# A change to a kernel

A Trainium2 kernel in raw Bass. Each change is traced through the code before it is run; then its result is given, and at the end why.

## The inputs

From the reference program:

~~~python
kernel_name = 'mk_decoder_preln_d1_seqx_r8_83f4bb'
~~~

The reference program's inputs, by name, type and shape:

~~~text
x: float32 [64, 64, 128]
ctx_768: float32 [64, 64, 96]
L0_attn_key: float32 [4, 256, 128]
L0_attn_value: float32 [4, 256, 128]
L0_attn_in_proj_weight: float32 [384, 128]
L0_attn_out_proj_weight: float32 [128, 128]
L0_xattn_Wq: float32 [128, 128]
L0_xattn_bq: float32 [128]
L0_xattn_Wk: float32 [96, 128]
L0_xattn_bk: float32 [128]
L0_xattn_Wv: float32 [96, 128]
L0_xattn_bv: float32 [128]
L0_xattn_W1: float32 [128, 256]
L0_xattn_b1: float32 [256]
L0_xattn_W2: float32 [256, 128]
L0_xattn_b2: float32 [128]
L0_ffn_wq: float32 [128, 128]
L0_ffn_wk: float32 [128, 128]
L0_ffn_wv: float32 [128, 128]
L0_ffn_wo: float32 [128, 128]
L0_ffn_w_router: float32 [128, 8]
L0_ffn_wg: float32 [8, 128, 384]
L0_ffn_wu: float32 [8, 128, 384]
L0_ffn_wd: float32 [8, 384, 128]
L0_ffn_g1: float32 [128]
L0_ffn_g2: float32 [128]
~~~

## The kernel

This version passes the check below. Parts that the changes do not touch are left out, as marked.

~~~python
from contextlib import ExitStack
import numpy as np
import concourse.bass as bass
from concourse import mybir
F32 = mybir.dt.float32
BF16 = mybir.dt.bfloat16
I32 = mybir.dt.int32
U32 = mybir.dt.uint32
ALU = mybir.AluOpType
ACT = mybir.ActivationFunctionType
AX = mybir.AxisListType
P = 128
BATCH, SEQ, E, CE = 64, 64, 128, 96
HEADS, D = 16, 8
TOKENS = BATCH * SEQ
TILE, SUB = 512, 4
TILES = TOKENS // TILE
SUBS = TOKENS // P
EXPERTS, HIDDEN = 8, 384
# ... lines 20 to 23 left out
VW = HEADS * (D + 1)
PAD = 48
JOBS = 6
ITERS = TILES // 2
C_ID, C_ROT, C_LOW, C_COS, C_SIN, C_MASK, C_IOTA, C_BLK = 0, 128, 256, 384, 448, 512, 576, 584
C_ALL = C_BLK + BLOCKS
N_LOADS = 23
EXPORT = 3 * 16
def constants():
    c = np.zeros((P, C_ALL), np.float32)
    c[:, C_ID:C_ID + P] = np.eye(P)
    half = D // 2
    for o in range(P):
        d = o % D
        if d < half:
            c[o + half, C_ROT + o] = -1.0
        else:
            c[o - half, C_ROT + o] = 1.0
    c[:, C_LOW:C_LOW + P] = np.triu(np.ones((P, P)), 1)
    inv = 1.0 / 10000.0 ** (np.arange(0, D, 2, dtype=np.float32) / D)
    freqs = np.einsum("i,j->ij", np.arange(SEQ, dtype=np.float32), inv)
    emb = np.concatenate([freqs, freqs], axis=-1)
    c[:, C_COS:C_COS + SEQ] = np.tile(np.cos(emb).T, (HEADS, 1))
    c[:, C_SIN:C_SIN + SEQ] = np.tile(np.sin(emb).T, (HEADS, 1))
    q, k = np.arange(P)[:, None] % SEQ, np.arange(SEQ)[None, :]
    c[:, C_MASK:C_MASK + SEQ] = np.where(k > q, -1e30, 0.0)
# ... lines 50 to 71 stand in the diff
    return (j % JOBS) // 2
def wait(eng, sem, value):
    if not (isinstance(value, int) and value <= 0):
        eng.wait_ge(sem, value)
def build(nc, a, out):
    with ExitStack() as ctx:
        _build(nc, ctx, a, out)
def _build(nc, ctx, a, out):
    def sb(name, shape, dt=F32):
        return ctx.enter_context(nc.sbuf_tensor(name, shape, dt))
    def sem(name):
        return ctx.enter_context(nc.semaphore(name))
# ... lines 84 to 101 left out
    xin = [sb(f"xin{r}", [P, SUB, E]) for r in range(2)]
    cin = [sb(f"cin{r}", [P, SUB, CE]) for r in range(2)]
    xres = [sb(f"xres{r}", [P, SUB, E]) for r in range(2)]
    fres = [sb(f"fres{r}", [P, SUB, E]) for r in range(2)]
    xh = sb("xh", [P, SUB, E])
    hn = sb("hn", [P, SUB, E])
    hres = sb("hres", [P, SUB, E])
    base = sb("base", [P, SUB, E])
    lgs = sb("lgs", [P, SUB, EXPERTS])
    stats = sb("stats", [P, SUB, 6])
    mv = sb("mv", [P, SUB, 2])
    rstd = sb("rstd", [P, SUB])
    rboth = sb("rboth", [P, SUB])
    pt = sb("pt", [P, 4, SUB])
    xT = sb("xT", [P, TILE])
    cT = sb("cT", [CE, TILE])
    oT = sb("oT", [P, TILE])
    h1T = sb("h1T", [P, 2, TILE])
    hT = sb("hT", [P, TILE])
    rope = sb("rope", [P, 2, TILE])
    qT = [sb(f"qT{r}", [P, TILE]) for r in range(2)]
    kS = [sb(f"kS{r}", [P, TILE]) for r in range(2)]
    kbd = [sb(f"kbd{r}", [P, HEADS, TILE]) for r in range(2)]
    vbd = [sb(f"vbd{r}", [P, (2 * SUB + 1) * VW]) for r in range(2)]
# ... lines 126 to 132 stand in the diff
    zrow = sb("zrow", [P, E])
    turn = sb("turn", [P, 1])
    big = EXPERTS * SUBS
    route = kbd[1][:].rearrange("p h t -> p (h t)")
    spare = kbd[0][:].rearrange("p h t -> p (h t)")
    def grid(k):
        return route[:, k * big:(k + 1) * big].rearrange("p (s e) -> p s e", e=EXPERTS)
# ... lines 140 to 152 left out
    def spare_pair(at, n):
        return [spare[:, at + r * n:at + (r + 1) * n] for r in range(2)]
# ... lines 155 to 160 left out
    hn_all = route[:, 16 * big:].rearrange("p (s e) -> p s e", e=E)
    hn_dram = nc.dram_tensor("hn_dram", [P, SUBS, E], F32).ap()
    base_dram = nc.dram_tensor("base_dram", [P, SUBS, E], F32).ap()
    xs_dram = nc.dram_tensor("xs_dram", [BLOCKS * P, E], F32).ap()
# ... lines 165 to 172 stand in the diff
    pool_const = sem("pool_const")
    const_ready = sem("const_ready")
    setup_filled = sem("setup_filled")
    setup_drained = sem("setup_drained")
    x_loaded = [sem(f"x_loaded{r}") for r in range(2)]
    ctx_loaded = [sem(f"ctx_loaded{r}") for r in range(2)]
    kbd_loaded = [sem(f"kbd_loaded{r}") for r in range(2)]
    scores_ready = sem("scores_ready")
    rmax_ready = sem("rmax_ready")
    centered = sem("centered")
# ... lines 183 to 199 stand in the diff
    sel_ready = sem("sel_ready")
    ranks_ready = sem("ranks_ready")
    gap_ready = sem("gap_ready")
    weight_ready = sem("weight_ready")
# ... lines 204 to 220 left out
    def steps_before(i, j):
        return 4 + i * sum(steps.values()) + sum(steps[x] for x in range(1, j))
    def pair_no(i, j, p):
        return i * (JOBS * SUB) + j * SUB + p
    def tile_no(i, j):
        return 2 * i + 2 * (j // JOBS) + j % 2
    def tile_turn(i, j):
        return i + j // JOBS
    def job_turn(i, j):
        return 3 * i + j // 2
    def norm_index(i, j, which):
        if which == "pre":
            return j + 1 if isinstance(i, int) and i == 0 and j <= 1 else norms_before(i, j - 1) + 1
# ... lines 234 to 244 stand in the diff
        slot(0, 0)
        with eng.Fori(0, ITERS - 1) as i:
            for j in range(1, JOBS + 1):
# ... lines 248 to 265 stand in the diff
        def step(ins):
            n[0] += 1
            ins.then_inc(dve_chain, 1)
            dve.wait_ge(dve_chain, n[0])
        iota = const[:, C_IOTA:C_IOTA + EXPERTS].unsqueeze(1).broadcast_to([P, SUBS, EXPERTS])
        def wide(x):
            return x.unsqueeze(2).broadcast_to([P, SUBS, EXPERTS])
        dve.wait_ge(exported, EXPORT * (TILES + 1))
        for src, top, idx, oh in ((lg_all[:], top0, idx0, oh0), (second, top1, idx1, oh1)):
            step(V.reduce_max(top, src, AX.X))
            step(V.tensor_tensor(less, src, wide(top), ALU.is_lt))
# ... lines 277 to 281 left out
        V.tensor_tensor(sel3, oh0, oh1, ALU.add).then_inc(sel_ready, 1)
# ... lines 283 to 287 left out
        src, dst = scan0, scan1
        for k in (1, 2, 4, 8, 16):
            V.tensor_copy(dst[:, 0:k, :], src[:, 0:k, :])
            step(V.tensor_tensor(dst[:, k:, :], src[:, k:, :], src[:, 0:SUBS - k, :], ALU.add))
            src, dst = dst, src
# ... lines 293 to 314 left out
        V.tensor_scalar(expert_of[:], past_sum, float(EXPERTS - 1), None, ALU.min).then_inc(pos_ready, 1)
# ... lines 316 to 342 left out
    def experts_sp(sp):
        sp.wait_ge(scattered, 16 * 2 * SUBS)
# ... lines 345 to 348 left out
        def load(j, r):
            sp.dma_start(xb[r], one(xs_b, j)).then_inc(xb_loaded[r], 16)
        load(0, 0)
        load(1, 1)
        def step(j, r):
            if there(j + 2):
                sp.wait_ge(xbT_filled, j + 1)
                load(j + 2, r)
            if there(j - 1):
                sp.wait_ge(y_copied, j)
                sp.dma_start(one(ys_b, j - 1), yb[1 - r]).then_inc(ys_stored[1 - r], 16)
        blocks(sp, step)
        sp.wait_ge(y_copied, BLOCKS)
        sp.dma_start(one(ys_b, BLOCKS - 1), yb[(BLOCKS - 1) % 2]).then_inc(ys_stored[(BLOCKS - 1) % 2], 16)
        sp.dma_start(hn_all, base_dram).then_inc(base_loaded, 16)
        for t in range(TILES):
            sp.wait_ge(summed, (t + 1) * SUB)
            sp.dma_start(out_t[t], hn_all[:, t * SUB:(t + 1) * SUB, :]).then_inc(stored, 16)
        sp.wait_ge(stored, 16 * TILES)
    def experts_pe(pe):
# ... lines 369 to 372 left out
        def expert(j):
            at = expert_of[0:1, j:j + 1] if isinstance(j, int) else expert_of[0:1, bass.ds(j, 1)]
            return pe.value_load(at, min_val=0, max_val=EXPERTS - 1)
        def rows_T(j, r, half):
            pe.wait_ge(xb_loaded[r], half * 16 + 16)
            wait(pe, xbT_copied, j)
            nc.tensor.transpose(x_bank, xb[r], ident).then_inc(xbT_filled, 1)
        def gate_up(j, r):
            pe.wait_ge(xbT_copied, j + 1)
            wait(pe, h_ready, j - 1)
# ... lines 383 to 387 left out
        def hidden_T(j, r):
            pe.wait_ge(h_ready, j + 1)
            wait(pe, hbT_copied, j - 1)
# ... lines 391 to 393 left out
        def down(j, r):
            pe.wait_ge(hbT_copied, j + 1)
            wait(pe, y_copied, j)
# ... lines 397 to 416 left out
    def experts_act(act):
        def rows_out(j, r):
            act.wait_ge(xbT_filled, j + 1)
            wait(act, gu_filled, j - 1)
# ... lines 421 to 423 left out
        def step(j, r):
            act.wait_ge(gu_filled, j + 1)
            wait(act, h_ready, j - 1)
# ... lines 427 to 430 left out
            wait(act, y_filled, j - 1)
            nc.scalar.activation(hbT[r], h_bank[r], ACT.Copy, scale=0.5).then_inc(hbT_copied, 1)
        blocks(act, step)
    def experts_dve(dve):
        V = nc.vector
        def copy_y(j, r, half):
            dve.wait_ge(y_filled, j + 1)
            wait(dve, ys_stored[r], half * 16)
            V.tensor_scalar(yb[r], y_bank, 1.0, None, ALU.mult).then_inc(y_copied, 1)
        def step(j, r):
            dve.wait_ge(tanh_ready, j + 1)
            V.scalar_tensor_tensor(th[r], th[r], 1.0, g_bank[r], ALU.add, ALU.mult).then_inc(gated, 1)
            wait(dve, hbT_filled, j - 1)
            dve.wait_ge(gated, j + 1)
            V.tensor_tensor(hh[r], th[r], u_bank[r], ALU.mult).then_inc(h_ready, 1)
# ... lines 446 to 460 left out
        V = nc.vector
# ... lines 462 to 481 left out
    def _(sp):
        def load_tile(t, r):
            sp.dma_start(xin[r][:], dyn(x_t, t)).then_inc(x_loaded[r], 16)
            sp.dma_start(cin[r][:], dyn(c_t, t)).then_inc(ctx_loaded[r], 16)
# ... lines 486 to 499 left out
        assert len(loads) == N_LOADS
        for dst, src in loads:
            sp.dma_start(dst, src).then_inc(weights_loaded, 16)
        load_tile(0, 0)
        load_tile(1, 1)
        gu = w_gu[:].rearrange("p (e k h) -> p e k h", e=EXPERTS, k=2)
        sp.dma_start(gu[:, :, 0, :], a["L0_ffn_wg"].rearrange("x p h -> p x h")).then_inc(gate_up_loaded, 16)
        sp.dma_start(gu[:, :, 1, :], a["L0_ffn_wu"].rearrange("x p h -> p x h")).then_inc(gate_up_loaded, 16)
        wd_v = w_d[:].rearrange("p c (x e) -> p c x e", x=EXPERTS)
        for c in range(HC):
            sp.dma_start(wd_v[:, c], a["L0_ffn_wd"][:, c * P:(c + 1) * P, :].rearrange("x p e -> p x e"))\
# ... lines 511 to 517 stand in the diff
            t = tile_no(i, j)
            wait(sp, export_ready, t + 1)
            sl = slice(t * SUB, t * SUB + SUB) if isinstance(t, int) else bass.ds(t * SUB, SUB)
            sp.dma_start(hn_dram[:, sl, :], hn[:]).then_inc(exported, 16)
            sp.dma_start(base_dram[:, sl, :], base[:]).then_inc(exported, 16)
            sp.dma_start(lg_all[:, sl, :], lgs[:]).then_inc(exported, 16)
        sp.wait_ge(pool_const, 1)
        sp.sem_inc(exported, EXPORT)
        sp.dma_start(xs_dram.rearrange("(b p) e -> p b e", p=P),
                     zrow[:].unsqueeze(1).broadcast_to([P, BLOCKS, E])).then_inc(xs_cleared, 16)
# ... lines 528 to 534 stand in the diff
            if j in (5, 6):
                export(i, j - 1)
        walk(sp, slot)
        export(ITERS - 1, JOBS - 1)
        sp.wait_ge(exported, EXPORT * (TILES + 1))
        sp.wait_ge(scores_ready, TILES * 3 * SUB)
        sp.dma_start(hn_all, hn_dram).then_inc(hn_loaded, 16)
        experts_sp(sp)
    @block.tensor
    def _(pe):
        mm = nc.tensor.matmul
        def setup():
            pe.wait_ge(weights_loaded, 16 * N_LOADS)
            for k in range(4):
                last = nc.tensor.transpose(ps_g[:, k * P:(k + 1) * P], raw[:, k, :], ident)
# ... lines 550 to 552 left out
            for k in range(2):
                last = nc.tensor.transpose(ps_g[:, k * P:(k + 1) * P], w_f[:, k, :], ident)
            last.then_inc(setup_filled, 1)
            pe.wait_ge(setup_drained, 2)
            for k in range(2):
                last = mm(ps_g[:, k * P:(k + 1) * P], rawT[:, k, :], const[:, C_ROT:C_ROT + P],
# ... lines 559 to 595 stand in the diff
                    last = mm(ps_g[:, s * P:(s + 1) * P], oT[:, s * P:(s + 1) * P], w, start=True, stop=True)
            elif name in ("h0", "h1"):
                k = int(name[1])
                last = mm(ps_g[:], w1[:, k * P:(k + 1) * P], oT[:], start=True, stop=True)
            elif name == "ff":
                for s in range(SUB):
                    for k in range(2):
                        last = mm(ps_g[:, s * P:(s + 1) * P], h1T[:, k, s * P:(s + 1) * P], w2[:, k, :],
                                  start=(k == 0), stop=(k == 1))
            elif name == "lg":
                for s in range(SUB):
                    last = mm(ps_g[:, s * EXPERTS:(s + 1) * EXPERTS], hT[:, s * P:(s + 1) * P], w_r[:],
# ... lines 608 to 626 stand in the diff
                for b in range(2):
                    rows = slice(SEQ * b, SEQ * b + SEQ)
                    o = ps_s[half][rows, 8 * g:8 * g + 8, :]
                    if causal:
                        mm(o, identb[:, rows], maskb[:].unsqueeze(1).broadcast_to([P, 8, SEQ]),
                           start=True, stop=False)
                for b in range(2):
                    rows = slice(SEQ * b, SEQ * b + SEQ)
                    o = ps_s[half][rows, 8 * g:8 * g + 8, :]
                    tok = (2 * p + b) * SEQ
                    last = mm(o, qT[r][:, tok:tok + SEQ], kbd[r][:, 8 * g:8 * g + 8, tok:tok + SEQ],
                              start=not causal, stop=True)
            last.then_inc(scores_ready, 1)
        def transpose_probs(i, j, p):
            n = pair_no(i, j, p)
            pe.wait_ge(probs_ready, n + 1)
            flat = probs[p % 2][:].rearrange("p h k -> p (h k)")
            for g in range(2):
                wait(pe, probsT_copied, 2 * n + g - 1)
                for k in range(4):
                    c = (4 * g + k) * P
                    last = nc.tensor.transpose(ps_t[g][:, k, :], flat[:, c:c + P], ident)
                last.then_inc(probsT_filled, 1)
# ... lines 650 to 684 stand in the diff
    @block.scalar
    def _(act):
        def exps(i, j, p):
            n = pair_no(i, j, p)
            act.wait_ge(centered, n + 1)
# ... lines 690 to 707 stand in the diff
                ins = nc.scalar.activation(cT[:], ps_g[0:CE, :], ACT.Copy)
            elif name == "oT" and kind == 1:
                ins = nc.scalar.activation(oT[:], ps_g[:], ACT.Identity, bias=cols[:, 2:3])
            elif name == "oT":
                ins = nc.scalar.activation(oT[:], ps_g[:], ACT.Copy)
            elif name == "hT":
                ins = nc.scalar.activation(hT[:], ps_g[:], ACT.Copy)
            elif name in ("h0", "h1"):
                k = int(name[1])
                ins = nc.scalar.activation(h1T[:, k, :], ps_g[:], ACT.Relu, bias=cols[:, 3 + k:4 + k])
            elif name == "q":
                ins = (nc.scalar.activation(qT[r][:], ps_g[:], ACT.Identity, bias=cols[:, 0:1]) if kind == 1
                       else nc.scalar.activation(qT[r][:], ps_g[:], ACT.Copy))
# ... lines 721 to 727 stand in the diff
        act.wait_ge(setup_filled, 2)
        nc.scalar.activation(rawT[:].rearrange("p a b -> p (a b)"), ps_g[:, 0:2 * P], ACT.Copy)\
          .then_inc(setup_drained, 1)
        act.wait_ge(setup_filled, 3)
# ... lines 732 to 747 stand in the diff
    @block.vector
    def _(dve):
        V = nc.vector
        def softmax_shift(i, j, p):
            n = pair_no(i, j, p)
            dve.wait_ge(scores_ready, n + 1)
            V.reduce_max(rmax[p % 2][:], ps_s[p % 2][:], AX.X).then_inc(rmax_ready, 1)
            wait(dve, probsT_filled, 2 * (n - 1))
            dve.wait_ge(rmax_ready, n + 1)
# ... lines 757 to 777 stand in the diff
            wait_plain(stats_ready, m)
# ... lines 779 to 784 stand in the diff
                    if centre:
                        last = V.tensor_scalar(dst[:, s, :], src[:, s, :], mv[:, s, 0:1], factor[:, s:s + 1],
                                               ALU.subtract, ALU.mult)
                    else:
                        last = V.tensor_scalar(dst[:, s, :], src[:, s, :], factor[:, s:s + 1], None, ALU.mult)
            last.then_inc(normed, 1)
# ... lines 791 to 872 stand in the diff
        for k in range(2):
            V.tensor_scalar(w_f[:, k, :], rawf[:, k, :], cols[:, 5:6], None, ALU.mult)
# ... lines 875 to 906 stand in the diff
    @block.gpsimd
    def _(pool):
        G = nc.gpsimd
# ... lines 910 to 920 left out
        for r in range(2):
            v = vbd[r][:, 0:2 * SUB * VW].rearrange("p (b k c) -> p b k c", b=2 * SUB, k=HEADS // 2)
            for q in range(2):
                rows = slice(SEQ * q, SEQ * q + SEQ)
                last = G.memset(v[rows, :, :, q * (D + 1) + D:q * (D + 1) + D + 1], 1.0)
        last.then_inc(pool_const, 1)
        def chain(k0):
            count = [k0]
            def step(out_, x, y, op):
                wait(pool, pool_step, count[0])
# ... lines 931 to 954 left out
        G.tensor_scalar(w_gu[:], w_gu[:], cols[:, 6:7], None, ALU.mult).then_inc(gate_up_ready, 1)
        def slot(i, j):
# ... lines 957 to 959 left out
            if j in (1, 2):
                layer_norm(k0, m, False)
                pool.wait_ge(normed, m)
                G.tensor_tensor(xres[j - 1][:], xres[j - 1][:], b2[:].unsqueeze(1).broadcast_to([P, SUB, E]),
                                ALU.add).then_inc(b2_added, 1)
# ... lines 965 to 994 left out
~~~

## The check

Each version is built for the chip and then run in the instruction-level simulator with its race detector on. The run must end, and the outputs must be finite and agree with the reference within bounds. A version can fail by a data race, a semaphore race, a deadlock, NaN or inf, wrong values, a read of memory that it has not written, or a refusal by the build. The simulator fills memory that was never written with NaN and refuses most reads of bytes that still belong to an earlier tile. The race detector takes semaphore waits and drains, with what follows from them, as order. Queue order serves between TensorE's matmuls and transposes, except in the row-tile case below; on another engine it does not order a compute instruction's write after an earlier compute instruction's read, whatever the distance. It also counts as data races, when nothing orders them, two engines on one PSUM bank and 32-partition quadrant, reads included; two matmuls from different row tiles of one tiling mode into one bank and quadrant; and two Pool instructions in which different Q7 cores both read or both write the same 16 partitions, the cores being counted from each operand's start partition. A wait on an engine's compute instruction covers its earlier compute instructions. Most reads of SBUF or PSUM bytes last written under another tensor's name are refused, padding included.

## Change 1, to the kernel above

~~~diff
--- before.py
+++ after.py
@@ -50,22 +50,56 @@
     c[:, C_IOTA:C_IOTA + EXPERTS] = np.arange(EXPERTS)
     c[:, C_BLK:C_BLK + BLOCKS] = np.arange(BLOCKS)
     return c
-SLOT_FIRST = (("xT", "k"), ("q",), ("v0", "v1"), ())
-SLOT_A = (("oT", "wo", "cT"), ("k", "v0", "v1"), ("xT", "q"), ())
-SLOT_B = (("oT", "h0", "h1", "ff"), (), ("xT", "k", "kr"), ("q", "qr", "v0", "v1"))
-SLOT_C = (("oT", "wo"), ("xT", "k"), ("q", "v0", "v1"), ("hT", "lg"))
-SLOTS = {1: SLOT_A, 2: SLOT_A, 3: SLOT_B, 4: SLOT_B, 5: SLOT_C, 6: SLOT_C}
+SLOT_FIRST = ((("xT",), ("k",), ()), (("q",), ("v0",), ()), (("v1",), (), ()), ((), (), ()))
+SLOT_A = ((("cT",), ("oT", "k"), ("wo", "st")), (("v0", "ap"), ("xT",), ("v1",)),
+          (("q",), (), ()), ((), (), ()))
+SLOT_B = (((), ("oT",), ("h0", "h1")), (("ff", "st"), (), ("ap",)),
+          (("xT",), ("k",), ("kr",)), (("q",), ("qr",), ("v0", "v1")))
+SLOT_C = ((("st",), ("oT",), ("ap",)), (("xT", "wo"), ("k", "st2"), ("q",)),
+          (("v0", "ap2"), ("hT",), ("v1",)), (("lg",), (), ()))
+SLOTS = {0: SLOT_FIRST, 1: SLOT_A, 2: SLOT_A, 3: SLOT_B, 4: SLOT_B, 5: SLOT_C, 6: SLOT_C}
 PRE0 = ("xT", "k", "q", "v0", "v1")
-POST = {0: ("oT", "wo"), 1: ("oT", "h0", "h1", "ff"), 2: ("oT", "wo", "hT", "lg")}
-N_SLOT = {j: sum(len(c) for c in SLOTS[j]) for j in SLOTS}
-N_ITER = sum(N_SLOT.values())
-N_FIRST = len(PRE0) + sum(len(c) for c in SLOT_FIRST)
+POST = {0: ("oT", "wo"), 1: ("oT", "h0", "h1", "ff"), 2: ("oT", "wo", "st2", "ap2", "hT", "lg")}
+TAIL = ("oT", "wo", "st2", "ap2", "hT", "lg")
+ON_DVE_ONLY = ("st", "ap", "st2", "ap2")
+def ring_uses(j, last=False):
+    post = () if j == 0 else POST[((j - 1) % JOBS) // 2]
+    for p in range(SUB):
+        for place in range(3):
+            if place == 2 and p > 0:
+                yield p, place, "att"
+            for name in SLOTS[j][p][place]:
+                if name in post or not last:
+                    yield p, place, name
+    yield SUB - 1, 3, "att"
+def count(uses):
+    return sum(name not in ON_DVE_ONLY for _, _, name in uses)
+N_SLOT = {j: count(ring_uses(j)) for j in SLOTS}
+N_ITER = sum(N_SLOT[j] for j in range(1, JOBS + 1))
+N_FIRST = len(PRE0) + N_SLOT[0]
+assert N_ITER % 2 == 0
 NORMS = {1: 1, 2: 1, 3: 1, 4: 1, 5: 2, 6: 2}
 NORMS_ITER, NORMS_FIRST = sum(NORMS.values()), 2
-def glue_before(i, j):
-    if j == 0:
-        return len(PRE0)
-    return N_FIRST + i * N_ITER + sum(N_SLOT[x] for x in range(1, j))
+class Use:
+    def __init__(self, i, c):
+        self.i, self.c, self.bank = i, c, c % 2
+    def filled(self):
+        return self.i * N_ITER + (self.c + 1)
+    def before_in_bank(self):
+        return self.i * (N_ITER // 2) + self.c // 2
+    def drained(self):
+        return self.i * (N_ITER // 2) + (self.c // 2 + 1)
+def use_of(i, j, p, place, name, last=False):
+    base = len(PRE0) if j == 0 else N_FIRST + sum(N_SLOT[x] for x in range(1, j))
+    n = 0
+    for step in ring_uses(j, last):
+        if step == (p, place, name):
+            return Use(i, base + n)
+        n += step[2] not in ON_DVE_ONLY
+    raise ValueError(name)
+def named_use(i, j, name, last=False):
+    p, place, _ = next(x for x in ring_uses(j, last) if x[2] == name)
+    return use_of(i, j, p, place, name, last)
 def norms_before(i, j):
     return NORMS_FIRST + i * NORMS_ITER + sum(NORMS[x] for x in range(1, j))
 def kind_of(j):
@@ -126,7 +160,7 @@
     probs = [sb(f"probs{r}", [P, HEADS, SEQ]) for r in range(2)]
     probsT = [sb(f"probsT{r}", [P, HEADS // 2, P]) for r in range(2)]
     rmax = [sb(f"rmax{r}", [P, HEADS]) for r in range(2)]
-    rden = sb("rden", [P, HEADS])
+    rden = [sb(f"rden{r}", [P, HEADS]) for r in range(2)]
     att = [sb(f"att{r}", [P, SUB, E]) for r in range(2)]
     lg_all = sb("lg_all", [P, SUBS, EXPERTS])
     ones = sb("ones", [P, P])
@@ -165,8 +199,8 @@
     ys_dram = nc.dram_tensor("ys_dram", [BLOCKS * P, E], F32).ap()
     ps_s = [ctx.enter_context(nc.psum_tensor(f"ps_s{r}", [P, HEADS, SEQ], F32)) for r in range(2)]
     ps_t = [ctx.enter_context(nc.psum_tensor(f"ps_t{r}", [P, 4, P], F32)) for r in range(2)]
-    ps_o = ctx.enter_context(nc.psum_tensor("ps_o", [P, 512], F32))
-    ps_g = ctx.enter_context(nc.psum_tensor("ps_g", [P, 512], F32))
+    ring = [ctx.enter_context(nc.psum_tensor(f"ring{r}", [P, 512], F32)) for r in range(2)]
+    ps_o, ps_g = ring
     weights_loaded = sem("weights_loaded")
     gate_up_loaded = sem("gate_up_loaded")
     pool_clear = sem("pool_clear")
@@ -183,17 +217,15 @@
     probs_ready = sem("probs_ready")
     probsT_filled = sem("probsT_filled")
     probsT_copied = sem("probsT_copied")
-    out_ready = sem("out_ready")
     rden_ready = sem("rden_ready")
-    heads_ready = sem("heads_ready")
-    glue_filled = sem("glue_filled")
-    glue_drained = sem("glue_drained")
+    ring_filled = sem("ring_filled")
+    ring_drained = [sem(f"ring_drained{r}") for r in range(2)]
     stats_ready = sem("stats_ready")
     mv_ready = sem("mv_ready")
     pool_step = sem("pool_step")
     normed = sem("normed")
     b2_added = sem("b2_added")
-    roped = sem("roped")
+    rotated = sem("rotated")
     exported = sem("exported")
     export_ready = sem("export_ready")
     dve_chain = sem("dve_chain")
@@ -234,11 +266,6 @@
         if isinstance(i, int) and i == ITERS - 1:
             return norms_before(i, JOBS - 1) + (1 if j == JOBS - 2 else 2)
         return norms_before(i, j + 1) + 2
-    def key_uses(i, j):
-        if isinstance(i, int) and i == 0 and j <= 1:
-            return glue_before(0, 0) * j + 2
-        flat = sum(SLOTS[j - 1], ())
-        return glue_before(i, j - 1) + flat.index("kr" if kind_of(j) == 2 else "k") + 1
     def is_last(i, j):
         return isinstance(i, int) and i == ITERS - 1 and j == JOBS - 1
     def walk(eng, slot):
@@ -248,18 +275,35 @@
                 slot(i, j)
         for j in range(1, JOBS):
             slot(ITERS - 1, j)
-    def glue_uses(i, j, p):
-        chunks = SLOT_FIRST if j == 0 else SLOTS[j]
+    def steps_at(i, j, p, place):
         post = () if j == 0 else POST[kind_of(j - 1)]
-        if is_last(i, j):
-            chunks = [[name for name in c if name in post] for c in chunks]
-        n = glue_before(i, j) + sum(len(c) for c in chunks[:p])
-        for k, name in enumerate(chunks[p]):
-            yield n + k, name, j - 1 if name in post else j + 1
-    def tail_uses():
-        n = glue_before(ITERS - 1, JOBS - 1) + len(POST[2])
-        for k, name in enumerate(POST[2]):
-            yield n + k, name, JOBS - 1
+        last = is_last(i, j)
+        for name in SLOTS[j][p][place]:
+            if name in post:
+                yield use_of(i, j, p, place, name, last), name, j - 1
+            elif not last:
+                yield use_of(i, j, p, place, name), name, j + 1
+    def att_use(i, j, p):
+        place = (p + 1, 2) if p < SUB - 1 else (p, 3)
+        return use_of(i, j, *place, "att", is_last(i, j))
+    def source(i, j, name):
+        if name in TAIL[0:2] + ("h0", "h1", "hT", "ff", "lg"):
+            if isinstance(i, int) and i == ITERS - 1 and j == JOBS - 1:
+                return tail_use(name)
+            return named_use(i, j + 1, name, is_last(i, j + 1))
+        if isinstance(i, int) and i == 0 and j == 0:
+            return Use(0, PRE0.index(name))
+        return named_use(i, j - 1, name)
+    def att_before(i, j, p):
+        if p >= 2:
+            return att_use(i, j, p - 2)
+        if j == 1:
+            return Use(i, N_FIRST - 2 + p)
+        return att_use(i, j - 1, p + 2)
+    def tail_use(name):
+        names = [x for x in TAIL if x not in ON_DVE_ONLY]
+        c = N_FIRST + sum(N_SLOT[x] for x in range(1, JOBS - 1)) + count(ring_uses(JOBS - 1, True))
+        return Use(ITERS - 1, c + names.index(name))
     def route_dve(dve):
         V = nc.vector
         n = [0]
@@ -511,7 +555,11 @@
               .then_inc(gate_up_loaded, 16)
         def spread_keys(i, j):
             r = j % 2
-            sp.wait_ge(glue_drained, key_uses(i, j))
+            if kind_of(j) == 2:
+                sp.wait_ge(rotated, 2 * tile_no(i, j) + 1)
+            else:
+                u = source(i, j, "k")
+                sp.wait_ge(ring_drained[u.bank], u.drained())
             for h in range(HEADS):
                 sp.dma_start(kbd[r][D * h:D * h + D, h, :], kS[r][D * h:D * h + D, :]).then_inc(kbd_loaded[r], 16)
         def export(i, j):
@@ -528,7 +576,8 @@
         spread_keys(0, 0)
         def slot(i, j):
             if j in (3, 4) and not (isinstance(i, int) and i == ITERS - 1):
-                wait(sp, glue_drained, glue_before(i, j))
+                u = named_use(i, j - 2, "q")
+                sp.wait_ge(ring_drained[u.bank], u.drained())
                 load_tile(2 * i + 2 + (j - 3), j - 3)
             if not is_last(i, j):
                 spread_keys(i, j + 1)
@@ -559,37 +608,55 @@
                           start=True, stop=True)
             last.then_inc(setup_filled, 1)
             pe.wait_ge(setup_drained, 3)
-        def transposes(src, rows=P):
+        def transposes(ps_g, src, rows=P):
             for s in range(SUB):
                 last = nc.tensor.transpose(ps_g[0:rows, s * P:(s + 1) * P], src[:, s, :], ident)
             return last
-        def values(src, w, half):
+        def values(ps_g, src, w, half):
             for b in range(SUB):
                 col = (half * SUB + b) * SEQ
                 for q in range(2):
                     last = mm(ps_g[SEQ * q:SEQ * q + SEQ, b * P:(b + 1) * P], src[:, col:col + SEQ], w,
                               start=True, stop=True)
             return last
-        def use(n, name, i, j):
+        def copied(uses, u=None):
+            need = {}
+            for x in uses:
+                need[x.bank] = max(need.get(x.bank, 0), x.c // 2 + 1)
+            if u is not None:
+                need[u.bank] = max(need.get(u.bank, 0), u.c // 2)
+            i = (u or uses[0]).i
+            for bank, c in sorted(need.items()):
+                wait(pe, ring_drained[bank], i * (N_ITER // 2) + c)
+        def use(u, name, i, j):
             kind = kind_of(j)
             r = j % 2
+            if name in ON_DVE_ONLY:
+                return
             if name == "xT":
                 pe.wait_ge(normed, norm_index(i, j, "pre"))
-            if name == "hT":
+            elif name == "hT":
                 pe.wait_ge(normed, norm_index(i, j, "post"))
+            elif name == "cT":
+                pe.wait_ge(ctx_loaded[r], 16 * (tile_turn(i, j) + 1))
             if name == "oT":
-                pe.wait_ge(heads_ready, pair_no(i, j, SUB - 1) + 1)
-            if name == "cT":
-                pe.wait_ge(ctx_loaded[r], 16 * (tile_turn(i, j) + 1))
-            wait(pe, glue_drained, n)
+                needs = [att_use(i, j, SUB - 1)]
+            elif name in ("xT", "hT", "cT"):
+                needs = []
+            else:
+                names = {"wo": ("oT",), "h0": ("oT",), "h1": ("oT",), "ff": ("h0", "h1"), "lg": ("hT",)}
+                names = names.get(name, ("cT",) if kind == 1 and name != "q" else ("xT",))
+                needs = [source(i, j, x) for x in names]
+            copied(needs, u)
+            ps_g = ring[u.bank]
             if name == "xT":
-                last = transposes(xh)
+                last = transposes(ps_g, xh)
             elif name == "cT":
-                last = transposes(cin[r], CE)
+                last = transposes(ps_g, cin[r], CE)
             elif name == "oT":
-                last = transposes(att[r])
+                last = transposes(ps_g, att[r])
             elif name == "hT":
-                last = transposes(hn)
+                last = transposes(ps_g, hn)
             elif name == "wo":
                 w = w_a[:, 3, :] if kind == 0 else w_f[:, 5, :]
                 for s in range(SUB):
@@ -608,19 +675,22 @@
                               start=True, stop=True)
             elif name in ("v0", "v1"):
                 src, w = {0: (xT, w_a[:, 2, :]), 1: (cT, w_x[0:CE, 2, :]), 2: (xT, w_f[:, 2, :])}[kind]
-                last = values(src, w, int(name[1]))
+                last = values(ps_g, src, w, int(name[1]))
             else:
                 w = {(0, "q"): w_a[:, 0, :], (0, "k"): w_a[:, 1, :], (1, "q"): w_x[:, 0, :],
                      (1, "k"): w_x[0:CE, 1, :], (2, "q"): w_f[:, 0, :], (2, "k"): w_f[:, 1, :],
                      (2, "qr"): w_f[:, 3, :], (2, "kr"): w_f[:, 4, :]}[kind, name]
                 last = mm(ps_g[:], w, (cT if kind == 1 and name == "k" else xT)[:], start=True, stop=True)
-            last.then_inc(glue_filled, 1)
+            last.then_inc(ring_filled, 1)
         def scores(i, j, p):
             n = pair_no(i, j, p)
             r, half = j % 2, p % 2
             if p == 0:
                 pe.wait_ge(kbd_loaded[r], 16 * HEADS * (job_turn(i, j) + 1))
-                pe.wait_ge(glue_drained, glue_before(i, j))
+                if kind_of(j) == 2:
+                    pe.wait_ge(rotated, 2 * tile_no(i, j) + 2)
+                else:
+                    copied([source(i, j, "q")])
             wait(pe, centered, n - 1)
             causal = kind_of(j) != 1
             for g in range(2):
@@ -650,35 +720,43 @@
         def attend(i, j, p):
             n = pair_no(i, j, p)
             r = j % 2
-            wait(pe, heads_ready, n)
+            u = att_use(i, j, p)
             pe.wait_ge(probsT_copied, 2 * n + 2)
-            if p == 0:
-                pe.wait_ge(glue_drained, glue_before(i, j))
-            o = ps_o[:, 0:2 * (VW + PAD)].rearrange("p (b c) -> p b c", b=2)
+            copied([source(i, j, x) for x in ("v0", "v1")] if p == 0 and j != 1 else [], u)
+            o = ring[u.bank][:, 0:2 * (VW + PAD)].rearrange("p (b c) -> p b c", b=2)
             for k in range(HEADS // 2):
                 c = 2 * (D + 1) * k
                 v = vbd[r][:, 2 * p * VW + c:2 * p * VW + c + 2 * VW].rearrange("p (b c) -> p b c", b=2)
                 last = mm(o[:, :, c:c + PAD], probsT[p % 2][:, k, :], v[:, :, 0:PAD], start=True, stop=True)
-            last.then_inc(out_ready, 1)
+            last.then_inc(ring_filled, 1)
         setup()
         for k, name in enumerate(PRE0):
-            use(k, name, 0, 0)
+            use(Use(0, k), name, 0, 0)
         scores(0, 0, 0)
         def slot(i, j):
             for p in range(SUB):
                 if p < SUB - 1:
                     scores(i, j, p + 1)
+                for u, name, jj in steps_at(i, j, p, 0):
+                    use(u, name, i, jj)
                 transpose_probs(i, j, p)
-                for n, name, jj in glue_uses(i, j, p):
-                    use(n, name, i, jj)
-                attend(i, j, p)
+                for u, name, jj in steps_at(i, j, p, 1):
+                    use(u, name, i, jj)
+                if p > 0:
+                    attend(i, j, p - 1)
+                for u, name, jj in steps_at(i, j, p, 2):
+                    use(u, name, i, jj)
+            attend(i, j, SUB - 1)
             if not is_last(i, j):
                 scores(i, j + 1, 0)
         walk(pe, slot)
-        for n, name, j in tail_uses():
-            use(n, name, ITERS - 1, j)
+        for name in TAIL:
+            if name not in ON_DVE_ONLY:
+                use(tail_use(name), name, ITERS - 1, JOBS - 1)
         pe.wait_ge(sel_ready, 1)
-        pe.wait_ge(glue_drained, glue_before(ITERS - 1, JOBS - 1) + 2 * len(POST[2]))
+        for name in ("hT", "lg"):
+            u = tail_use(name)
+            pe.wait_ge(ring_drained[u.bank], u.drained())
         mm(ps_g[:, 0:SUBS * EXPERTS], const[:, C_LOW:C_LOW + P], sel[:], start=True, stop=True)
         mm(ps_g[:, 256:512], ones[:], sel[:], start=True, stop=True).then_inc(ranks_ready, 1)
         experts_pe(pe)
@@ -690,18 +768,20 @@
             nc.scalar.activation(probs[p % 2][:], probs[p % 2][:], ACT.Exp, scale=SCALE).then_inc(probs_ready, 1)
         def copy_probsT(i, j, p):
             n = pair_no(i, j, p)
-            wait(act, out_ready, n - 1)
+            if not (isinstance(n, int) and n < 2):
+                act.wait_ge(ring_filled, att_before(i, j, p).filled())
             for g in range(2):
                 act.wait_ge(probsT_filled, 2 * n + g + 1)
                 nc.scalar.activation(probsT[p % 2][:, 4 * g:4 * g + 4, :], ps_t[g][:], ACT.Copy)\
                   .then_inc(probsT_copied, 1)
-        def use(n, name, i, j):
+        def use(u, name, i, j):
             kind, r = kind_of(j), j % 2
-            if name in ("wo", "ff", "lg", "v0", "v1", "qr", "kr") or (kind == 2 and name in ("q", "k")):
+            if name in ("wo", "ff", "lg", "v0", "v1", "qr", "kr") + ON_DVE_ONLY or (kind == 2 and name in ("q", "k")):
                 return
             if name == "k":
                 wait(act, kbd_loaded[r], 16 * HEADS * job_turn(i, j))
-            act.wait_ge(glue_filled, n + 1)
+            act.wait_ge(ring_filled, u.filled())
+            ps_g = ring[u.bank]
             if name == "xT":
                 ins = nc.scalar.activation(xT[:], ps_g[:], ACT.Copy)
             elif name == "cT":
@@ -721,7 +801,7 @@
             elif name == "k":
                 ins = (nc.scalar.activation(kS[r][:], ps_g[:], ACT.Identity, bias=cols[:, 1:2]) if kind == 1
                        else nc.scalar.activation(kS[r][:], ps_g[:], ACT.Copy))
-            ins.then_inc(glue_drained, 1)
+            ins.then_inc(ring_drained[u.bank], 1)
         act.wait_ge(weights_loaded, 16 * N_LOADS)
         act.wait_ge(setup_filled, 1)
         nc.scalar.activation(w_a[:].rearrange("p a b -> p (a b)"), ps_g[:], ACT.Copy).then_inc(setup_drained, 1)
@@ -732,16 +812,19 @@
         nc.scalar.activation(w_f[:, 3:5, :].rearrange("p a b -> p (a b)"), ps_g[:, 0:2 * P], ACT.Copy)\
           .then_inc(setup_drained, 1)
         for k, name in enumerate(PRE0):
-            use(k, name, 0, 0)
+            use(Use(0, k), name, 0, 0)
         def slot(i, j):
             for p in range(SUB):
                 exps(i, j, p)
+                for u, name, jj in steps_at(i, j, p, 0):
+                    use(u, name, i, jj)
                 copy_probsT(i, j, p)
-                for n, name, jj in glue_uses(i, j, p):
-                    use(n, name, i, jj)
+                for place in (1, 2):
+                    for u, name, jj in steps_at(i, j, p, place):
+                        use(u, name, i, jj)
         walk(act, slot)
-        for n, name, j in tail_uses():
-            use(n, name, ITERS - 1, j)
+        for name in TAIL:
+            use(None if name in ON_DVE_ONLY else tail_use(name), name, ITERS - 1, JOBS - 1)
         act.wait_ge(gap_ready, 1)
         nc.scalar.activation(w1st[:], gap[:], ACT.Exp).then_inc(weight_ready, 1)
         experts_act(act)
@@ -757,21 +840,23 @@
             V.tensor_tensor(probs[p % 2][:], ps_s[p % 2][:],
                             rmax[p % 2][:].unsqueeze(2).broadcast_to([P, HEADS, SEQ]), ALU.subtract)\
              .then_inc(centered, 1)
-        def normalise(n, r, p):
-            dve.wait_ge(out_ready, n + 1)
+        def normalise(i, j, p):
+            n, r, u = pair_no(i, j, p), j % 2, att_use(i, j, p)
+            dve.wait_ge(ring_filled, u.filled())
             halves = []
             for b in range(2):
                 rows = slice(SEQ * b, SEQ * b + SEQ)
-                o = ps_o[rows, b * (VW + PAD):b * (VW + PAD) + VW].rearrange("p (h c) -> p h c", h=HEADS)
+                at = b * (VW + PAD)
+                o = ring[u.bank][rows, at:at + VW].rearrange("p (h c) -> p h c", h=HEADS)
                 halves.append((rows, o))
-                last = V.reciprocal(rden[rows, :], o[:, :, D])
+                last = V.reciprocal(rden[p % 2][rows, :], o[:, :, D])
             last.then_inc(rden_ready, 1)
             dve.wait_ge(rden_ready, n + 1)
             for rows, o in halves:
                 last = V.tensor_tensor(att[r][rows, p, :].rearrange("p (h d) -> p h d", h=HEADS), o[:, :, 0:D],
-                                       rden[rows, :].unsqueeze(2).broadcast_to([SEQ, HEADS, D]), ALU.mult)
-            last.then_inc(heads_ready, 1)
-        def norm(m, factors_at, src, pieces):
+                                       rden[p % 2][rows, :].unsqueeze(2).broadcast_to([SEQ, HEADS, D]), ALU.mult)
+            last.then_inc(ring_drained[u.bank], 1)
+        def stats_of(m, src):
             for s in range(SUB):
                 last = V.bn_stats(stats[:, s, :], src[:, s, :])
             last.then_inc(stats_ready, 1)
@@ -779,6 +864,7 @@
             for s in range(SUB):
                 last = V.bn_aggr(mv[:, s, :], stats[:, s, :])
             last.then_inc(mv_ready, 1)
+        def apply(factors_at, src, pieces):
             dve.wait_ge(pool_step, factors_at)
             for dst, factor, centre in pieces:
                 for s in range(SUB):
@@ -791,82 +877,83 @@
         def wait_plain(sem_, value):
             dve.wait_ge(sem_, value)
             V.tensor_copy(turn[:], small[:, 0:1])
-        def pre_norm(i, j):
+        def pre_stats(i, j):
             kind, r = kind_of(j), j % 2
-            m = norm_index(i, j, "pre")
-            at = 2 * (j + 1) if isinstance(i, int) and i == 0 and j <= 1 else steps_before(i, j - 1)
-            if not (isinstance(i, int) and i == 0 and j <= 1):
-                at = at + (7 if kind == 2 else 2)
             if kind == 0:
                 dve.wait_ge(x_loaded[r], 16 * (tile_turn(i, j) + 1))
-                norm(m, at, xin[r], ((xh, rstd, True),))
-            elif kind == 1:
-                norm(m, at, xres[r], ((xh, rstd, True),))
             else:
-                norm(m, at, xres[r], ((fres[r], rstd, True), (xh, rboth, True)))
-        def values_out(n, i, j, half):
+                u = source(i, j - 2, "wo" if kind == 1 else "ff")
+                dve.wait_ge(ring_drained[u.bank], u.drained())
+            stats_of(norm_index(i, j, "pre"), (xin if kind == 0 else xres)[r])
+        def pre_apply(i, j):
+            kind, r = kind_of(j), j % 2
+            if isinstance(i, int) and i == 0 and j <= 1:
+                at = 2 * (j + 1)
+            else:
+                at = steps_before(i, j - 1) + (7 if kind == 2 else 2)
+            src = (xin if kind == 0 else xres)[r]
+            apply(at, src, ((fres[r], rstd, True), (xh, rboth, True)) if kind == 2 else ((xh, rstd, True),))
+        def values_out(u, i, j, half):
             r = j % 2
-            dve.wait_ge(glue_filled, n + 1)
+            dve.wait_ge(ring_filled, u.filled())
+            ps_g = ring[u.bank]
             v = vbd[r][:, 4 * half * VW:4 * (half + 1) * VW].rearrange("p (b k c) -> p b k c", b=4, k=HEADS // 2)
             ps = ps_g[:].rearrange("p (b k c) -> p b k c", b=4, k=HEADS // 2)
             for q in range(2):
                 rows = slice(SEQ * q, SEQ * q + SEQ)
                 last = V.tensor_copy(v[rows, :, :, q * (D + 1):q * (D + 1) + D], ps[rows, :, :, q * D:q * D + D])
-            last.then_inc(glue_drained, 1)
+            last.then_inc(ring_drained[u.bank], 1)
         def table(c):
             return const[:, c:c + SEQ].unsqueeze(1).broadcast_to([P, 2 * SUB, SEQ])
         def by_seq(ap):
             return ap.rearrange("p (b q) -> p b q", q=SEQ)
-        def use(n, name, i, j):
+        def use(u, name, i, j):
             kind, r = kind_of(j), j % 2
-            if name in ("v0", "v1"):
-                values_out(n, i, j, int(name[1]))
-            elif name == "wo" and kind == 0:
-                dve.wait_ge(glue_filled, n + 1)
-                V.tensor_tensor(xres[r][:], ps_g[:].rearrange("p (s e) -> p s e", s=SUB), xin[r][:], ALU.add)\
-                 .then_inc(glue_drained, 1)
-                dve.wait_ge(glue_drained, n + 1)
-                pre_norm(i, j + 2)
-            elif name == "ff":
-                dve.wait_ge(b2_added, tile_no(i, j) + 1)
-                dve.wait_ge(glue_filled, n + 1)
-                V.tensor_tensor(xres[r][:], ps_g[:].rearrange("p (s e) -> p s e", s=SUB), xres[r][:], ALU.add)\
-                 .then_inc(glue_drained, 1)
-                dve.wait_ge(glue_drained, n + 1)
-                pre_norm(i, j + 2)
-            elif name == "wo":
-                dve.wait_ge(glue_filled, n + 1)
-                V.tensor_tensor(hres[:], ps_g[:].rearrange("p (s e) -> p s e", s=SUB), fres[r][:], ALU.add)\
-                 .then_inc(glue_drained, 1)
-            elif name == "lg":
-                dve.wait_ge(glue_filled, n + 1)
-                V.tensor_copy(lgs[:].rearrange("p s e -> p (s e)"), ps_g[:, 0:SUB * EXPERTS])\
-                 .then_inc(glue_drained, 1)
-                dve.wait_ge(glue_drained, n + 1)
-                V.tensor_tensor(base[:], hres[:], xres[r][:], ALU.add).then_inc(export_ready, 1)
-            elif kind == 2 and name in ("q", "k"):
-                dve.wait_ge(glue_filled, n + 1)
-                V.tensor_tensor(by_seq(rope[:, 0, :]), by_seq(ps_g[:]), table(C_COS), ALU.mult)\
-                 .then_inc(glue_drained, 1)
-            elif name in ("qr", "kr"):
-                dve.wait_ge(glue_filled, n + 1)
-                V.tensor_tensor(by_seq(rope[:, 1, :]), by_seq(ps_g[:]), table(C_SIN), ALU.mult)\
-                 .then_inc(roped, 1)
-                dve.wait_ge(roped, 2 * tile_no(i, j) + (1 if name == "kr" else 2))
-                if name == "kr":
-                    wait(dve, kbd_loaded[r], 16 * HEADS * job_turn(i, j))
-                dst = (qT if name == "qr" else kS)[r]
-                ins = V.tensor_tensor(dst[:], rope[:, 0, :], rope[:, 1, :], ALU.add)
-                ins.then_inc(glue_drained, 1)
-        def rms_norm(i, j):
-            t = tile_no(i, j)
-            dve.wait_ge(exported, EXPORT * (t + 1))
-            m = norm_index(i, j, "post")
+            if name == "st":
+                pre_stats(i, j)
+            elif name == "ap":
+                pre_apply(i, j)
+            elif name == "st2":
+                wo = source(i, j, "wo")
+                dve.wait_ge(ring_drained[wo.bank], wo.drained())
+                stats_of(norm_index(i, j, "post"), hres)
+            elif name == "ap2":
+                dve.wait_ge(exported, EXPORT * (tile_no(i, j) + 1))
+                apply(rms_at(i, j), hres, ((hn, rstd, False),))
+            elif name in ("v0", "v1"):
+                values_out(u, i, j, int(name[1]))
+            elif name in ("wo", "ff", "lg", "qr", "kr") or (kind == 2 and name in ("q", "k")):
+                if name == "ff":
+                    dve.wait_ge(b2_added, tile_no(i, j) + 1)
+                dve.wait_ge(ring_filled, u.filled())
+                ps_g = ring[u.bank]
+                drained = ring_drained[u.bank]
+                by_sub = ps_g[:].rearrange("p (s e) -> p s e", s=SUB)
+                if name == "wo" and kind == 0:
+                    V.tensor_tensor(xres[r][:], by_sub, xin[r][:], ALU.add).then_inc(drained, 1)
+                elif name == "ff":
+                    V.tensor_tensor(xres[r][:], by_sub, xres[r][:], ALU.add).then_inc(drained, 1)
+                elif name == "wo":
+                    V.tensor_tensor(hres[:], by_sub, fres[r][:], ALU.add).then_inc(drained, 1)
+                elif name == "lg":
+                    V.tensor_copy(lgs[:].rearrange("p s e -> p (s e)"), ps_g[:, 0:SUB * EXPERTS]).then_inc(drained, 1)
+                    dve.wait_ge(drained, u.drained())
+                    V.tensor_tensor(base[:], hres[:], xres[r][:], ALU.add).then_inc(export_ready, 1)
+                elif name in ("q", "k"):
+                    V.tensor_tensor(by_seq(rope[:, 0, :]), by_seq(ps_g[:]), table(C_COS), ALU.mult)\
+                     .then_inc(drained, 1)
+                else:
+                    V.tensor_tensor(by_seq(rope[:, 1, :]), by_seq(ps_g[:]), table(C_SIN), ALU.mult)\
+                     .then_inc(drained, 1)
+                    dve.wait_ge(drained, u.drained())
+                    if name == "kr":
+                        wait(dve, kbd_loaded[r], 16 * HEADS * job_turn(i, j))
+                    dst = (qT if name == "qr" else kS)[r]
+                    V.tensor_tensor(dst[:], rope[:, 0, :], rope[:, 1, :], ALU.add).then_inc(rotated, 1)
+        def rms_at(i, j):
             if isinstance(i, int) and i == ITERS - 1:
-                at = steps_before(i, JOBS - 1) + (4 if j == JOBS - 2 else 8)
-            else:
-                at = steps_before(i, j + 1) + 6
-            norm(m, at, hres, ((hn, rstd, False),))
+                return steps_before(i, JOBS - 1) + (4 if j == JOBS - 2 else 8)
+            return steps_before(i, j + 1) + 6
         dve.wait_ge(weights_loaded, 16 * N_LOADS)
         V.tensor_copy(identb[:], ident)
         V.tensor_copy(maskb[:], const[:, C_MASK:C_MASK + SEQ])
@@ -875,32 +962,27 @@
         V.tensor_scalar(w_f[:, 2, :], w_f[:, 2, :], cols[:, 5:6], None, ALU.mult)
         V.tensor_scalar(w_r[:], w_r[:], cols[:, 6:7], None, ALU.mult).then_inc(const_ready, 1)
         dve.wait_ge(pool_const, 1)
-        pre_norm(0, 0)
+        pre_stats(0, 0)
+        pre_apply(0, 0)
         for k, name in enumerate(PRE0):
-            use(k, name, 0, 0)
-        pre_norm(0, 1)
+            use(Use(0, k), name, 0, 0)
+        pre_stats(0, 1)
+        pre_apply(0, 1)
         def slot(i, j):
             for p in range(SUB):
                 softmax_shift(i, j, p)
-                n = pair_no(i, j, p)
+                for u, name, jj in steps_at(i, j, p, 0):
+                    use(u, name, i, jj)
+                for u, name, jj in steps_at(i, j, p, 1):
+                    use(u, name, i, jj)
                 if p > 0:
-                    normalise(n - 1, j % 2, p - 1)
-                elif j > 0:
-                    normalise(n - 1, (j - 1) % 2, SUB - 1)
-                if p == 0 and j in (5, 6) and not is_last(i, j):
-                    pre_norm(i, j + 1)
-                for m, name, jj in glue_uses(i, j, p):
-                    use(m, name, i, jj)
-                if p == 2 and j in (5, 6):
-                    dve.wait_ge(glue_drained, glue_before(i, j) + 2)
-                    rms_norm(i, j - 1)
+                    normalise(i, j, p - 1)
+                for u, name, jj in steps_at(i, j, p, 2):
+                    use(u, name, i, jj)
+            normalise(i, j, SUB - 1)
         walk(dve, slot)
-        normalise(pair_no(ITERS - 1, JOBS - 1, SUB - 1), (JOBS - 1) % 2, SUB - 1)
-        for n, name, j in tail_uses():
-            use(n, name, ITERS - 1, j)
-            if name == "wo":
-                dve.wait_ge(glue_drained, n + 1)
-                rms_norm(ITERS - 1, j)
+        for name in TAIL:
+            use(None if name in ON_DVE_ONLY else tail_use(name), name, ITERS - 1, JOBS - 1)
         route_dve(dve)
         experts_dve(dve)
         combine_dve(dve)
~~~

### Trace

1. Hunks, in order.
- Slot tables: three places per pair; `att` joins the ring; `Use` gives `bank = c % 2`.
- `rden` doubled.
- `ps_o`, `ps_g` become `ring[0]`, `ring[1]`.
- Semaphores: `out_ready`, `heads_ready`, `glue_*`, `roped` go; `ring_filled`, `ring_drained[2]`, `rotated` come.
- Index helpers `steps_at`, `att_use`, `source`, `att_before`, `tail_use`.
- SP: new waits for `spread_keys` and `load_tile`.
- PE: `copied` waits; `attend` one pair late; tail waits.
- ACT: `copy_probsT` wait; drains per bank.
- DVE: `norm` split into stats and apply; `normalise` drains the ring; the rope add raises `rotated`.

2. Numbering. PRE0 is 0–4.
- Slot 0: xT5 k6 q7 v0 8 att9 v1 10 att11 att12 att13; `N_FIRST` = 14.
- Slot 1: cT14 oT15 k16 wo17 v0 18 xT19 att20 v1 21 q22 att23–25; slot 2 is 26–37.
- Slot 3: oT38 h0 39 h1 40 ff41 att42 xT43 k44 att45 kr46 q47 qr48 att49 v0 50 v1 51 att52; slot 4 is 53–67.
- Slot 5: oT68 xT69 wo70 k71 att72 q73 v0 74 hT75 att76 v1 77 lg78 att79 att80; slot 6 is 81–93.
`N_ITER` = 2·(12+15+13) = 80, even, so the assert holds and banks keep parity across trips. PSUM: 4+2+2 = 8 banks.

3. Does the loop seam line up? Slot 6 of trip i−1 ends at 80i+12 and 80i+13, both `att`. `att_before` for j=1 gives `Use(i, 12+p)`, and `att_use(i,0,3)` for oT15 gives c=13. Both name those uses, for i=0 and i=2 alike. Last slot (i=3, j=5): oT68 wo69 att70 hT71 att72 lg73 att74 att75; tail oT76 wo77 hT78 lg79. `source(3,4,…)` passes `last=True`, and `source(3,5,…)` returns `tail_use`. The final PE waits cover 78 (bank 0) and 79 (bank 1) before `ps_g` is rewritten.

4. Can `ring_drained[b]`, raised by ACT and DVE, be met by the wrong increment? `copied` makes use c wait for `c // 2`, the drain of c−2, and the drain of c follows `ring_filled` of c. Increments per bank form one chain. Each use has one drainer: ACT returns for exactly the names DVE takes, and `normalise` drains `att` on its last multiply. The same chain keeps two engines off one bank. Use 1 on `ring[1]` follows `setup_drained` 3.

5. `attend` skips the value wait for j=1. For i=0, att20 waits for the drain of 18, behind 8 and 10 in bank 0. For i>0, v0 is 87 and v1 is 90 of the earlier trip; uses 89 and 92 already waited on those drains. Overwriting `vbd[r]`: `values_out` waits `ring_filled` of a use that PE issues after att3 of job j−2, and that wait covers earlier PE instructions.

6. `probsT[p%2]`: ACT waits `att_before(...).filled()`, the attend of pair n−2, which PE issues during step p−1; `attend` still waits `probsT_copied 2n+2`. `rden[p%2]`: the reciprocal of n overwrites what the multiply of n−2 read; `dve.wait_ge(rden_ready, n)` in pair n−1 sits after that multiply. `att[r]`: oT waits the drain of att3; the next writes follow a later `ring_filled`.

7. `rope`, now that the add comes after the drain. Does q47 overwrite `rope[:,0]` under the kr46 add? DVE order: kr multiply, wait, add, `softmax_shift(3)` with `reduce_max` then `wait_ge(rmax_ready, n+1)`, then q47. That wait covers the add, hence also the qr48 write of `rope[:,1]`. The add's reads are covered by `dve.wait_ge(drained, u.drained())`. `rotated` order is kr, qr of job 4, then of job 5: 4i+1 to 4i+4, matching `2*tile_no+1` on SP and `+2` in `scores`. `kS` keeps its `kbd_loaded` waits; `kbd[r]` is rewritten after a k or kr fill, issued after the scores of job j−2.

8. `stats`, `mv`, `rstd`. Each slot alternates st and ap (slot C: st, ap, st2, ap2), the order `norm_index` assumes. `bn_aggr` follows `stats_ready`, covering the earlier apply's `mv` reads. A `rmax_ready` wait lies between consecutive `stats_of` calls (slot C: st at p0, st2 at p1), covering the earlier `bn_aggr` read of `stats`. The Pool chain is left out; the `pool_step` targets and the sequence of `mv_ready` increments are unaltered. `pre_stats` for job 2 waits wo17, for job 4 ff41, st2 waits wo70: each the writer of its source.

9. Other single buffers. `xh`: ap in slot 1 follows the wait on v0 18, in slot 3 on ff41, in slot 5 on att67, each after the earlier xT transposes. `hres`: wo83 overwrites what the `base` add of lg78 read; `rden_ready` in `normalise(2)` lies between, and likewise between lg73 and tail wo77. `hn`, `lgs`, `base`: ap2 waits `exported` ahead of all three writes. `xT`, `cT`, `oT`, `h1T`, `hT`: ACT writes after the fill, which trails every earlier PE reader; `needs` names the right source (cT for k and v of kind 1, both h0 and h1 for ff).

10. `load_tile` in slot 3 waits the drain of q22. `cin[0]` was read by cT14, earlier on PE. `xin[0]` was read by wo17 on DVE; xT19 waited that drain in bank 1, and q22 follows. Slot 4 repeats this with 34, 26, 29, 31.

11. A cycle? All three engines visit ring uses in rising c. Slot 1: PE cT14 needs att12 drained, done before DVE's `normalise(3)`; ACT runs exps(0), cT14, copy(0), oT15, matching PE. xT19 needs ap, which DVE reaches after v0 18, already filled. Slot 5: xT69 needs ap at p0, hT75 needs ap2 after v0 74. `scores(p+1)` needs only the shift of p−1. `scores(j+1,0)` needs keys that SP spreads after k or kr of the same slot; `export(4)` follows lg78 and precedes ap2 of slot 6. Every wait points backward.

12. Operands: each DVE instruction has at most one PSUM tensor input; `attend` writes with `start=True` into columns 0–366 of one bank and `normalise` reads only those; `rden[p%2]` is written per half before its read.

13. No fault was found in the printed lines. The riskiest new access is the q47 write to `rope[:,0]` after the kr add, closed by `dve.wait_ge(rmax_ready, n + 1)`; next is the skipped value wait for j=1, closed by the bank waits in `copied`. The version is expected to pass.

Verdict before the run: it passes the check (chance of passing: 85 in 100).

### Result

The version passed the check.

## Why change 1 passed

A near version failed with a data race:

~~~text
RaceCondition: Single-core race (core 0)
WRITE(rden) without proper synchronization with prior op READ(rden) which is DVE instruction #59, but this WRITE is only synchronized with DVE instructions through #58.
Prior Instruction I-4437 : DVE TensorTensor wait:S[rden_ready]>=3 out=[dt.float32@att0_set+256:[[512, 64], [1, 128]]] in=[dt.float32@ring0_set:[[512, 64], [9, 16], [1, 8]], dt.float32@rden_set:[[16, 64], [1, 16], [0, 8]]] op=AluOpType.mult 
Current Instruction I-4440 : DVE Reciprocal wait:S[ring_filled]>=14 out=[dt.float32@rden_set:[[16, 64], [1, 16]]] in=[dt.float32@ring1_set+8:[[512, 64], [9, 16]]] 
~~~

From that version to this one (the hunks that bear on the fault; 4 others are left out):

~~~diff
--- before.py
+++ after.py
@@ -161,5 +161,5 @@
     probsT = [sb(f"probsT{r}", [P, HEADS // 2, P]) for r in range(2)]
     rmax = [sb(f"rmax{r}", [P, HEADS]) for r in range(2)]
-    rden = sb("rden", [P, HEADS])
+    rden = [sb(f"rden{r}", [P, HEADS]) for r in range(2)]
     att = [sb(f"att{r}", [P, SUB, E]) for r in range(2)]
     lg_all = sb("lg_all", [P, SUBS, EXPERTS])
@@ -852,10 +850,10 @@
                 o = ring[u.bank][rows, at:at + VW].rearrange("p (h c) -> p h c", h=HEADS)
                 halves.append((rows, o))
-                last = V.reciprocal(rden[rows, :], o[:, :, D])
+                last = V.reciprocal(rden[p % 2][rows, :], o[:, :, D])
             last.then_inc(rden_ready, 1)
             dve.wait_ge(rden_ready, n + 1)
             for rows, o in halves:
                 last = V.tensor_tensor(att[r][rows, p, :].rearrange("p (h d) -> p h d", h=HEADS), o[:, :, 0:D],
-                                       rden[rows, :].unsqueeze(2).broadcast_to([SEQ, HEADS, D]), ALU.mult)
+                                       rden[p % 2][rows, :].unsqueeze(2).broadcast_to([SEQ, HEADS, D]), ALU.mult)
             last.then_inc(ring_drained[u.bank], 1)
         def stats_of(m, src):
~~~

The near version broke at `rden` in `normalise`. The `heads_ready` and `out_ready` waits are gone, and the ring has two banks. So on the ring `attend` for pair n waits only for the drain of use c−2, apart from the value waits at p=0. Where the `att` uses of pairs n−1 and n are neighbours, as 12 and 13 are, `dve.wait_ge(ring_filled, u.filled())` does not cover the multiply of pair n−1.

The near version's message shows this with a single `rden`. The multiply I-4437 (`rden_ready>=3`, pair 2, use 12, `ring0`) reads `rden`. The reciprocal I-4440 (`ring_filled>=14`, use 13, `ring1`) overwrites it. These are `normalise(i, j, p - 1)` at p=3 and the closing `normalise(i, j, SUB - 1)`, with no DVE step between them. The deciding rule comes from the check and the message: outside TensorE, queue order does not place a compute instruction's write after an earlier compute instruction's read. For the chip, the Trainium skill's page "VectorE: DVE Perf Modes" measures only read-after-write.

`rden[p % 2]` moves the hazard to pair n−2, since `SUB` is even. That multiply is issued before the reciprocal of pair n−1. `dve.wait_ge(rden_ready, n + 1)` in pair n−1 waits on that reciprocal, so it covers the multiply. In the earlier kernel, `wait(pe, heads_ready, n)` in `attend`, followed by `dve.wait_ge(out_ready, n + 1)`, protected the single buffer.

The trace in hindsight. Step 8 is false in one place: no `rmax_ready` wait lies between the `stats_of` calls of `pre_stats(0, 0)` and `pre_stats(0, 1)`, which run before any `softmax_shift`. There the order comes from `ring_filled` in `values_out`: PE fills those uses only after its wait on `normed`, which follows the first `bn_aggr`. Two slips change nothing: in step 6, at p=1 the attend of pair n−2 is issued at the end of the previous slot, not during step 0; in step 12 the last column written is 365. Step 6 decided it: it closed `rden[p%2]` with the `rden_ready` wait of pair n−1, the hazard that the near version's run names. Step 13 did not rank `rden` among the riskiest accesses, and no step noted that uses 12 and 13 are normalised with no DVE wait on the multiply between them. The numbering 14, 12, 15, 13 and 80 recounts. Step 8 rested on the left-out Pool chain for the reads of `mv` and the writes of `rstd`; step 7 leaned on the `rmax_ready` wait in `softmax_shift`, which is printed. The result settles the Pool doubt for the simulator only; the chip is not run.

To carry over. When a single PSUM buffer becomes a two-bank ring and its handshake semaphores are removed, check each SBUF scratch tile that the consumer engine writes and then reads, here `rden`. Its next write needs a wait or an explicit drain covering the previous read, above all where two consumer steps run back to back.
